# A change to a kernel

A Trainium2 kernel in raw Bass. Each change is traced through the code before it is run; then its result is given, and at the end why.

## The inputs

From the reference program:

~~~python
kernel_name = 'mk_conv_preact_d2_conv_nchw512_r2_324dd7'
~~~

The reference program's inputs, by name, type and shape:

~~~text
x: float32 [4, 256, 32, 32]
L0_conv_h_qkv_w: float32 [256, 384]
L0_conv_h_proj_w: float32 [128, 128]
L0_conv_h_proj_b: float32 [128]
L0_conv_l_q_w: float32 [256, 128]
L0_conv_l_kv_w: float32 [256, 256]
L0_conv_l_proj_w: float32 [128, 128]
L0_conv_l_proj_b: float32 [128]
L1_conv_weight: float32 [256, 256, 3, 3]
L1_conv_bias: float32 [256]
L1_conv_mask_weight: float32 [256]
L1_conv_filter: float32 [256, 1]
~~~

## The kernel

This version passes the check below. Parts that the changes do not touch are left out, as marked.

~~~python
from contextlib import ExitStack
import concourse.bass as bass
from concourse import mybir
F32 = mybir.dt.float32
F32R = mybir.dt.float32r
I32 = mybir.dt.int32
ALU = mybir.AluOpType
ACT = mybir.ActivationFunctionType
AX_X = mybir.AxisListType.X
P = 128
B, C, H, W = 4, 256, 32, 32
KT = C // P
HW = H * W
WS = 2
NW = WS * WS
HG, WG = H // WS, W // WS
G = HG * WG
HALF = 512
HEADS, HD = 4, 32
SCALE = HD ** -0.5
MT = G // P
LT = HEADS * MT
SC = 3 * HD
SM = SC + 2
NB = HW // P
TAPS = 9
POS = 4
ROWS = 3
WT = W // 2
RING = 3
GROUP = 8
EPS = 1e-5
ROUND = 12582912.0
MAGIC = 0x5F3759DF
IX_SUM = float(W * H * (H + 1) // 2)
LIN = 2.0 / (H - 1)
C_ID, C_GRP, C_HEAD, C_ONE = 0, P, 2 * P, 2 * P + HD
C_IX = C_ONE + HD
C_POS = C_IX + H
C_ALL = C_POS + H
SEL_COLS = NW * P
WQ, WK, WV, WLQ, WLK, WLV = (P * i for i in range(6))
WCOLS = 6 * P
SPLITS = (slice(WLQ, WLK), slice(WLK, WCOLS), slice(WQ, WLQ))
LA_SLOT = (0, 1, 2, 0, 1, 2, 0, 1)
ST_SLOT = (0, 1, 0, 1, 1, 0, 2, 1)
PB_SLOT = (0, 1, 0, 2)
V_SUM, V_DIFF, V_LEFT, V_RIGHT = range(POS)
EVENTS = KT * POS
POS_MM = KT * ROWS * 3
OUT_MM = POS * POS_MM
CONV_MM = KT * OUT_MM
ROW_ORDER = ((0, -1, 1), (-1, 1, 0))
LAST_ORDER = tuple((o, pos) for phase in range(2) for o in range(KT) for pos in range(2 * phase, 2 * phase + 2))
LAST_STORE = [max(LAST_ORDER.index((o, pos)) for pos in range(POS)) + 1 for o in range(KT)]
RAW_TAPS = TAPS * C
EARLY = 8
REST = (4, 3, 5, 3, 4, 8)
FRONT = (0, 0, 0, 0, 8, 5, 5, 5, 5, 5, 6, 10, 23)
WARM = (5, 0, 0, 0, 0, 0, 6, 1, 2, 4, 4)
N_GN, N_MASK, N_SOFT, N_POOL, N_BLOCKS, N_FOLD = 20, 17, 7, 4, 3, 4
GN_SENT, SOFT_READ = 4, 2
def wait_count(eng, sem, n):
    if not (isinstance(n, int) and n <= 0):
        eng.wait_ge(sem, n)
class Chain:
    def __init__(self, eng, sem, length, image):
        self.eng, self.sem, self.base, self.length, self.n = eng, sem, image * length, length, 0
    def __call__(self, ins):
        self.n += 1
        ins.then_inc(self.sem, 1)
        if self.n < self.length:
            self.eng.wait_ge(self.sem, self.base + self.n)
def build(nc, x, wqkv, whp, wlp, bh, bl, cw, cb, mw, filt, consts, selectors, out):
    with ExitStack() as ctx:
        def sb(name, shape, dt=F32):
            return ctx.enter_context(nc.sbuf_tensor(name, shape, dt))
        def sem(name):
            return ctx.enter_context(nc.semaphore(name))
        xy = sb("xy", [P, RING * KT * HW])
        cst = sb("cst", [P, C_ALL])
        sel = sb("sel", [P, NW, P], F32R)
        w_hi = sb("w_hi", [P, KT, WCOLS], F32R)
        w_lo = sb("w_lo", [P, KT, WCOLS], F32R)
# ... lines 85 to 90 left out
        xn = sb("xn", [P, KT, HW])
        p_w = sb("p_w", [P, HW], F32R)
        pool_hi, pool_lo = [p_w[:, i * KT * G:(i + 1) * KT * G].rearrange("p (k g) -> p k g", k=KT) for i in range(2)]
        q_w = sb("q_w", [P, HW])
        k_w = sb("k_w", [P, HW])
        v_w = sb("v_w", [P, HW])
        qs = sb("qs", [P, HEADS, HW], F32R)
        ks = sb("ks", [P, HEADS, G], F32R)
        lv = sb("lv", [P, MT, P])
        probs_at = nc.sbuf_base
        probs = sb("probs", [P, LT, HW])
        qk = probs[:, LT - NW:LT, :]
        xn_hi, xn_lo = [nc.alloc_sbuf_tensor_at(name, [P, KT, HW], F32R, offset=probs_at + (LT - NW + i * KT) * HW * 4)
# ... lines 104 to 123 left out
        mv = [sb(f"mv{i}", [P, KT, 2]) for i in range(2)]
# ... lines 125 to 129 left out
        cps = ctx.enter_context(nc.psum_tensor("cps", [P, 2, HALF], F32))
        slot = [ctx.enter_context(nc.psum_tensor(f"slot{i}", [P, 2, HALF], F32)) for i in range(3)]
# ... lines 132 to 140 left out
        gn_c = [sem("gn1_c"), sem("gn2_c")]
# ... lines 142 to 159 left out
        pb_pe, pv_ready = sem("pb_pe"), sem("pv_ready")
        pv_pool, pv_dve = sem("pv_pool"), sem("pv_dve")
        st_pe, st_exp = sem("st_pe"), sem("st_exp")
# ... lines 163 to 170 left out
        def img(b, k, lo=0, n=HW):
            at = (b % RING) * KT * HW + k * HW + lo
            return xy[:, at:at + n]
        def run(step):
            for b in range(B):
                step(b, b == 0, b == B - 1)
        @block.sync
        def _(sp):
            def load(b):
                for k in range(KT):
                    sp.dma_start(img(b, k), x[b, k]).then_inc(x_in[b] if b else x_in[0][k], 16)
            load(0)
            sp.dma_start(cst[:], consts).then_inc(cst_in, 16)
            for c0, src in zip((WQ, WLQ, WLK), wqkv):
                for k in range(KT):
# ... lines 186 to 189 left out
            def store(b, o):
                sp.wait_ge(conv_out, b * EVENTS + (LAST_STORE[o] if b == B - 1 else (o + 1) * POS))
                sp.dma_start(out[b, o], img(b, o)).then_inc(out_done, 16)
            def stack(b):
                def queries(part, parts, half, done):
                    n = slice(half * HALF, (half + 1) * HALF)
                    sp.dma_start(qs[HD * part:HD * (part + 1), :, n].bitcast(F32),
                                 parts[:, n].bitcast(F32)).then_inc(done, 16)
                def keys(part, parts):
                    sp.dma_start(ks[HD * part:HD * (part + 1)].bitcast(F32), parts.bitcast(F32)).then_inc(stacked, 16)
                sp.wait_ge(lq_act, b + 1)
                queries(0, lq_hi, 0, stacked)
# ... lines 202 to 211 left out
            def stack_maxima(b):
                sp.wait_ge(lm_dve, (b + 1) * 2)
                for i, t in enumerate((lm_hi, lm_lo)):
                    sp.dma_start(qs[SC + i:SC + i + 1].bitcast(F32), t.bitcast(F32)).then_inc(max_stacked, 16)
            def step(b, first, last):
                if not first:
                    store(b - 1, 0)
                if not last:
                    stack(b + 1)
                    stack_maxima(b + 1)
                if not first:
                    store(b - 1, 1)
                if b + RING - 1 < B and not first:
                    sp.wait_ge(out_done, b * KT * 16)
                    load(b + RING - 1)
# ... lines 227 to 236 left out
        CONST_LOADS = 8 * 16
        STACK, STACK_LATE, MAX_STACK = 6 * 16, 3 * 16, 2 * 16
        @block.gpsimd
        def _(pool):
            def mask_sum_of(k):
                nc.gpsimd.tensor_tensor(mask[:, k].rearrange("p (h w) -> p h w", h=H),
                                        rw[:, k, 0].unsqueeze(2).to_broadcast([P, H, W]),
                                        rw[:, k, 1].unsqueeze(1).to_broadcast([P, H, W]),
                                        ALU.add).then_inc(msum, 1)
            def mask_sum(b, pooled):
                pool.wait_ge(mask_c, (b + 1) * N_MASK)
                pool.wait_ge(pool_c, pooled * N_POOL)
                for k in range(KT):
                    mask_sum_of(k)
            def products(b):
                for j in range(NW):
                    nc.gpsimd.tensor_tensor(
                        qk[:, j].rearrange("p (n w) -> p n w", n=NW),
                        q_w[:].rearrange("p (n w) -> p n w", n=NW),
                        k_w[:, j * G:(j + 1) * G].unsqueeze(1).to_broadcast([P, NW, G]),
                        ALU.mult).then_inc(prod_ready, 1)
# ... lines 258 to 260 left out
                def link(ins, wait):
                    ins.then_inc(cw_split, 1)
                    if wait:
                        pool.wait_ge(cw_split, done + wait)
                def high(pos, tap):
                    return nc.gpsimd.tensor_scalar(cw_hi[:, k, pos], taps[:, tap], 1.0, 0.0, ALU.mult, ALU.add)
                def low(pos, tap):
                    return nc.gpsimd.tensor_tensor(cw_lo[:, k, pos], taps[:, tap], cw_hi[:, k, pos].bitcast(F32),
                                                   ALU.subtract)
# ... lines 270 to 284 left out
            def step(b, first, last):
                pool.wait_ge(proj_pe, b * 5 + 5)
                pool.wait_ge(qkv_sb, b * 3 + 2)
                wait_count(pool, mask_c, b * N_MASK)
                products(b)
                if first:
                    conv_weights(0, 1)
                    conv_weights(1, 0)
                    conv_weights(1, 1)
                else:
                    mask_sum(b - 1, b + 1)
                    pool.wait_ge(pv_ready, b * NW + 2)
                    nc.gpsimd.tensor_tensor(pv[0], pv[0], pv[1], ALU.add).then_inc(pv_pool, 1)
            nc.gpsimd.memset(l_max[:], 0.0).then_inc(zeroed, 1)
            pool.wait_ge(w_split, 1)
            for i, cols in enumerate(SPLITS):
                if i == 1:
                    pool.wait_ge(gn_c[0], N_GN)
                nc.gpsimd.tensor_tensor(w_lo[:, :, cols], raw_w[:, :, cols], w_hi[:, :, cols].bitcast(F32),
                                        ALU.subtract).then_inc(w_split, 1)
# ... lines 305 to 313 left out
        def _(act):
            def scaled(b, k, t):
                src = img(b, k).rearrange("p (hg a wg b) -> p a b hg wg", hg=HG, a=WS, wg=WG, b=WS)
                dst = t[:, k].rearrange("p (a b hg wg) -> p a b hg wg", a=WS, b=WS, hg=HG)
                for a in range(WS):
                    last = nc.scalar.activation(dst[:, a], src[:, a], ACT.Identity,
                                                bias=gn[0][:, 6, k:k + 1], scale=gn[0][:, 5, k:k + 1])
                return last
            def normalise_first():
                act.wait_ge(gn_c[0], N_GN)
                for k in range(KT):
                    scaled(0, k, xn_hi).then_inc(xhi_ready, 1)
            def normalise(b):
                act.wait_ge(gn_c[0], (b + 1) * N_GN)
                act.wait_ge(xlo_ready, b * KT)
                act.wait_ge(pool_c, b * N_POOL)
                act.wait_ge(pv_dve, b * 2)
                for k in range(KT):
                    scaled(b, k, xn).then_inc(xn_ready, 1)
                act.wait_ge(lpv_pe, b)
                for k in range(KT):
                    act.wait_ge(xn_ready, b * KT + k + 1)
                    nc.scalar.copy(xn_hi[:, k], xn[:, k]).then_inc(xhi_ready, 1)
            def projections(b, first):
                wait_count(act, lpv_pe, b)
                act.wait_ge(proj_pe, b * 5 + 1)
                nc.scalar.copy(lq_hi, flat[0]).then_inc(lq_act, 1)
                act.wait_ge(proj_pe, b * 5 + 2)
                if first:
                    act.wait_ge(w_split, 1 + len(SPLITS))
                nc.scalar.copy(lk_hi, slot[1][:, 0, 0:G]).then_inc(lk_act, 1)
                nc.scalar.activation(lv[:].rearrange("p a b -> p (a b)"), slot[1][:, 1, 0:MT * P], ACT.Copy,
                                     scale=1.0 / NW).then_inc(lk_act, 1)
                wait_count(act, y_ready, b * KT)
                for i, (src, dst) in enumerate(((flat[2], q_w), (flat[0], k_w), (flat_cps if first else flat[1], v_w))):
                    act.wait_ge(proj_pe, b * 5 + i + 3)
                    nc.scalar.copy(dst[:], src).then_inc(qkv_sb, 1)
            def normalise_y_of(b, k):
                nc.scalar.activation(xn[:, k], img(b, k), ACT.Identity, bias=gn[1][:, 6, k:k + 1],
                                     scale=gn[1][:, 5, k:k + 1]).then_inc(yn_ready, 1)
            def normalise_y(b, normalised):
                act.wait_ge(gn_c[1], (b + 1) * N_GN)
                act.wait_ge(xlo_ready, normalised * KT)
                act.wait_ge(pool_c, normalised * N_POOL)
                for k in range(KT):
                    normalise_y_of(b, k)
            def rectify(b, k):
                act.wait_ge(masked, b * KT + k + 1)
                nc.scalar.activation(xn[:, k], mask[:, k], ACT.Relu).then_inc(relu, 1)
            def conv_high(b, phase):
                wait_count(act, conv_pe, (b - 1) * EVENTS + POS + 2 * (phase + 1))
                for k in range(KT):
                    act.wait_ge(v_f32, b * POS + phase * KT + k + 1)
                    conv_high_of(k, phase)
            def conv_high_of(k, phase):
                nc.scalar.copy(v_hi[:, k, 2 * phase:2 * phase + 2].rearrange("p a b -> p (a b)"),
                               mask[:, k]).then_inc(v_act, 1)
            def exp_scores(b, tiles):
                for i in tiles:
                    act.wait_ge(st_pe, b * LT + i + 1)
                    nc.scalar.activation(probs[:, i], flat[ST_SLOT[i]], ACT.Exp, scale=SCALE / NW)\
                        .then_inc(st_exp, 1)
            def step(b, first, last):
                if first:
                    act.wait_ge(w_in, 3 * KT * 16)
                    nc.scalar.copy(w_hi[:], raw_w).then_inc(w_split, 1)
                    normalise_first()
                projections(b, first)
                if not first:
                    normalise_y(b - 1, b + 1)
                    rectify(b - 1, 0)
                act.wait_ge(ssum_pe, b + 1)
                nc.scalar.copy(q_w[:], flat_cps if first else flat[0]).then_inc(ssum_sb, 1)
                if not first:
                    rectify(b - 1, 1)
                act.wait_ge(soft_c, b * N_SOFT + SOFT_READ)
                nc.scalar.activation(s_exp, s_exp, ACT.Exp, scale=SCALE).then_inc(sexp, 1)
                if not first:
                    conv_high(b - 1, 0)
                exp_scores(b, range(2))
                if not first:
                    conv_high(b - 1, 1)
                exp_scores(b, range(2, LT - NW))
                act.wait_ge(pt_pe, b + 1)
                nc.scalar.copy(p_w[:], flat[2]).then_inc(pt_act, 1)
                exp_scores(b, range(LT - NW, LT))
                if not last:
                    normalise(b + 1)
            run(step)
            for k in range(KT):
                act.wait_ge(gn_last[k], N_GN)
                normalise_y_of(B - 1, k)
            for k in range(KT):
                rectify(B - 1, k)
                for phase in range(2):
                    act.wait_ge(conv_pe, (B - 2) * EVENTS + POS + 2 * (phase + 1))
                    act.wait_ge(v_f32, (B - 1) * POS + k * 2 + phase + 1)
                    conv_high_of(k, phase)
        def last_bank(o, pos):
            return ((slot[0], slot[1]), (cps, slot[2]))[o][pos // 2][:, pos % 2]
        @block.vector
        def _(dve):
            class Statistics:
                def __init__(self, b, i, tiles=range(KT), done=None, sums=None, to=2):
                    self.b, self.i, self.tiles = b, i, tiles
                    self.at = slice(tiles[0], tiles[-1] + 1)
                    self.link = Chain(dve, gn_c[i], N_GN, b) if done is None else Chain(dve, done, N_GN, 0)
                    self.sums, self.sums_of = (gn_pe[i], b + 1) if sums is None else (sums, 1)
                    self.to = to
                def of_channels(self):
                    link, s, m, g, at = self.link, st[self.i], mv[self.i], gn[self.i], self.at
                    for k in self.tiles:
                        if self.b == 0 and self.i == 0:
                            dve.wait_ge(x_in[0][k], 16)
                        for half in range(2):
                            last = nc.vector.bn_stats(s[:, k, half], img(self.b, k, half * HALF, HALF))
                    link(last)
                    nc.vector.memset(g[:, 7, at], 0.0)
# ... lines 432 to 435 left out
                    link(nc.vector.tensor_tensor(m[:, at, 1], m[:, at, 1], g[:, 2, at], ALU.add))
                def of_groups(self):
                    dve.wait_ge(self.sums, self.sums_of)
                    n = len(self.tiles)
                    src = slot[self.to][:, 0, 0:2 * n].rearrange("p (k s) -> p s k", s=2)
                    self.link(nc.vector.tensor_copy(gn[self.i][:, 0:2, self.at], src))
                def scale_and_bias(self):
                    link, g = self.link, gn[self.i][:, :, self.at]
                    link(nc.vector.tensor_tensor(g[:, 2], g[:, 0], g[:, 0], ALU.mult))
                    link(nc.vector.scalar_tensor_tensor(g[:, 3], g[:, 1], EPS, g[:, 2], ALU.add, ALU.subtract))
                    link(nc.vector.tensor_scalar(g[:, 4], g[:, 3], -0.5, None, ALU.mult))
                    link(nc.vector.tensor_scalar(g[:, 7].bitcast(I32), g[:, 3].bitcast(I32), 1, None,
                                                 ALU.logical_shift_right))
                    link(nc.vector.tensor_scalar(g[:, 5].bitcast(I32), g[:, 7].bitcast(I32), -1.0, float(MAGIC),
                                                 ALU.mult, ALU.add))
                    for _ in range(3):
                        link(nc.vector.tensor_tensor(g[:, 7], g[:, 5], g[:, 5], ALU.mult))
                        link(nc.vector.tensor_tensor(g[:, 7], g[:, 7], g[:, 4], ALU.mult))
                        link(nc.vector.scalar_tensor_tensor(g[:, 5], g[:, 7], 1.5, g[:, 5], ALU.add, ALU.mult))
                    link(nc.vector.scalar_tensor_tensor(g[:, 6], g[:, 0], -1.0, g[:, 5], ALU.mult, ALU.mult))
                    assert link.n == N_GN
            def split_input(b, tiles=range(KT)):
                wait_count(dve, proj_pe, b * 5)
                for k in tiles:
                    dve.wait_ge(xhi_ready, b * KT + k + 1)
                    dve.wait_ge(xn_ready, b * KT + k + 1)
                    nc.vector.tensor_tensor(xn_lo[:, k], xn[:, k], xn_hi[:, k].bitcast(F32),
                                            ALU.subtract).then_inc(xlo_ready, 1)
            def pooling(b):
                link = Chain(dve, pool_c, N_POOL, b)
                link(nc.vector.tensor_tensor(pool_t, xn[:, :, 0:2 * G], xn[:, :, 2 * G:4 * G], ALU.add))
                link(nc.vector.tensor_tensor(pool_s, pool_t[:, :, 0:G], pool_t[:, :, G:2 * G], ALU.add))
                link(nc.vector.tensor_copy(pool_hi[:], pool_s))
                link(nc.vector.tensor_tensor(pool_lo[:], pool_s, pool_hi[:].bitcast(F32), ALU.subtract))
# ... lines 470 to 520 left out
            def masked_image(b, k):
                dve.wait_ge(msum, b * KT + k + 1)
                dve.wait_ge(yn_ready, b * KT + k + 1)
                nc.vector.scalar_tensor_tensor(mask[:, k], mask[:, k], -1.0, xn[:, k], ALU.max,
                                               ALU.mult).then_inc(masked, 1)
            def made(b, k, phase):
                return b * POS + (k * 2 + phase if b == B - 1 else phase * KT + k)
# ... lines 528 to 544 left out
            def conv_low(b, k, phase):
                dve.wait_ge(v_act, made(b, k, phase) + 1)
                part = slice(2 * phase, 2 * phase + 2)
                nc.vector.tensor_tensor(v_lo[:, k, part].rearrange("p a b -> p (a b)"), mask[:, k],
                                        v_hi[:, k, part].rearrange("p a b -> p (a b)").bitcast(F32),
                                        ALU.subtract).then_inc(v_dve, 1)
            def query_lo(b):
                dve.wait_ge(lq_act, b + 1)
                nc.vector.tensor_tensor(lq_lo, flat[0], lq_hi.bitcast(F32), ALU.subtract).then_inc(lq_dve, 1)
            def key_lo(b):
                dve.wait_ge(lk_act, b * 2 + 2)
                nc.vector.tensor_tensor(lk_lo, slot[1][:, 0, 0:G], lk_hi.bitcast(F32), ALU.subtract).then_inc(lk_dve, 1)
            def maxima(b, blocks):
                for n in blocks:
                    dve.wait_ge(la_pe, b * NB + n + 1)
                    nc.vector.tensor_reduce(l_max[:, bass.ds(n, HEADS, step=NB)],
                                            flat[LA_SLOT[n]].rearrange("p (h m) -> p h m", h=HEADS), AX_X, ALU.max,
                                            negate=True).then_inc(la_max, 1)
            def maxima_parts(b):
                dve.wait_ge(lmt_pe, b + 1)
                rows = slot[2][0:NB * HEADS, 0, 0:P]
                nc.vector.tensor_copy(lm_hi, rows).then_inc(lm_dve, 1)
                dve.wait_ge(lm_dve, b * 2 + 1)
                nc.vector.tensor_tensor(lm_lo, rows, lm_hi.bitcast(F32), ALU.subtract).then_inc(lm_dve, 1)
            def window_softmax(b):
# ... lines 570 to 580 left out
                link(nc.vector.tensor_tensor(e, e, s_hi, ALU.subtract))
            def conv_result(b, events):
                for e in events:
                    o, pos = divmod(e, POS)
                    dve.wait_ge(conv_pe, b * EVENTS + e + 1)
                    if pos >= 2:
                        dve.wait_ge(conv_out, b * EVENTS + o * POS + (V_DIFF, V_SUM)[pos - 2] + 1)
                    y = img(b, o).rearrange("p (m two) -> p two m", two=2)[:, (1, 0, 0, 1)[pos]]
                    if pos < 2:
                        ins = nc.vector.scalar_tensor_tensor(y, cps[:, pos], cbias[:, o:o + 1], y, ALU.add, ALU.add)
                    else:
                        ins = nc.vector.scalar_tensor_tensor(y, cps[:, pos - 2], (1.0, -1.0)[pos - 2], y, ALU.mult,
                                                             ALU.add)
                    ins.then_inc(conv_out, 1)
            def residual(b, k, s):
                dve.wait_ge(out_pe, b * 2 + k + 1)
                y = img(b, k).rearrange("p (hg a wg b) -> p a b hg wg", hg=HG, a=WS, wg=WG, b=WS)
                for n in range(NW):
                    dst = y[:, n // WS, n % WS]
                    last = nc.vector.scalar_tensor_tensor(
                        dst, flat[s][:, n * G:(n + 1) * G].rearrange("p (hg wg) -> p hg wg", hg=HG),
                        bias[:, k:k + 1], dst, ALU.add, ALU.add)
                last.then_inc(y_ready, 1)
            def carry():
                nc.vector.memset(idle[:], 0.0)
            def masks(b):
                dve.wait_ge(y_ready, (b + 1) * KT)
                carry()
                stats = Statistics(b, 1)
                stats.of_channels()
                line_sums(b)
                stats.of_groups()
                stats.scale_and_bias()
            def front(b, older=None, first=False):
                def older_result(e):
                    if older is not None:
                        conv_result(older, (POS + e,))
                query_lo(b)
                key_lo(b)
# ... lines 620 to 622 left out
                maxima(b, range(6))
                older_result(V_SUM)
                maxima(b, range(6, NB))
                maxima_parts(b)
                older_result(V_DIFF)
                if not first:
                    for k in range(KT):
                        masked_image(b - 1, k)
                    conv_tiles(b - 1, 0, 0)
                window_softmax(b)
                if not first:
                    conv_tiles(b - 1, 1, 0)
                older_result(V_LEFT)
                if not first:
                    for k in range(KT):
                        conv_low(b - 1, k, 0)
                    for k in range(KT):
                        conv_tiles(b - 1, k, 1)
                older_result(V_RIGHT)
                if not first:
                    for k in range(KT):
                        conv_low(b - 1, k, 1)
            def step(b, first, last):
                late = b + 1 == RING
                stats = Statistics(b + 1, 0)
                def next_statistics():
                    if not last:
                        dve.wait_ge(x_in[b + 1], KT * 16)
                        stats.of_channels()
                if not late:
                    next_statistics()
                for j in range(NW):
                    if j == 2:
                        if not first:
                            conv_result(b - 1, (V_SUM,))
                        if late:
                            next_statistics()
                        if not last:
                            stats.of_groups()
                    dve.wait_ge(pb_pe, b * NW + j + 1)
                    nc.vector.tensor_tensor(
                        pv[j].rearrange("p (n w) -> p n w", n=NW),
                        flat[PB_SLOT[j]].rearrange("p (n w) -> p n w", n=NW),
                        v_w[:, j * G:(j + 1) * G].unsqueeze(1).to_broadcast([P, NW, G]),
                        ALU.mult).then_inc(pv_ready, 1)
                dve.wait_ge(pv_ready, (b + 1) * NW)
                if first:
                    nc.vector.tensor_tensor(pv[0], pv[0], pv[1], ALU.add).then_inc(pv_pool, 1)
                nc.vector.tensor_tensor(pv[2], pv[2], pv[3], ALU.add).then_inc(pv_dve, 1)
                dve.wait_ge(pv_dve, b * 2 + 1)
                dve.wait_ge(pv_pool, b + 1)
                nc.vector.tensor_tensor(q_w[:], pv[0], pv[2], ALU.add).then_inc(pv_dve, 1)
                if not last:
                    stats.scale_and_bias()
                if not first:
                    conv_result(b - 1, (V_DIFF,))
                link = Chain(dve, blocks_c, N_BLOCKS, b)
                blocks = v_w[:].rearrange("p (n c) -> p n c", c=HD)
                inv = s_den[:].rearrange("p n h -> p (n h)")
                if last:
                    residual(b, 0, 1)
                    dve.wait_ge(y_ready, B * KT - 1)
                    half[0].of_channels()
                for i in range(2):
                    h = slice(i * HALF, (i + 1) * HALF)
                    dve.wait_ge(lden_pe, b * 2 + i + 1)
                    ins = nc.vector.transpose(v_w[:, h], flat[2][:, h])
                link(ins)
                link(nc.vector.reciprocal(inv, blocks[:, :, 0]))
                link(nc.vector.transpose(blocks, inv.unsqueeze(2).to_broadcast([P, HW // HD, HD])))
                if not last:
                    residual(b, 0, 1)
                dve.wait_ge(blocks_c, (b + 1) * N_BLOCKS)
                dve.wait_ge(lpv_pe, b + 1)
                nc.vector.tensor_tensor(k_w[:], flat[0], v_w[:], ALU.mult).then_inc(lnorm, 1)
                if last:
                    half[0].of_groups()
                    half[0].scale_and_bias()
                    residual(b, 1, 2)
                    last_front()
                    return
                split_input(b + 1)
                residual(b, 1, 2)
                pooling(b + 1)
                if not first:
                    conv_result(b - 1, (V_LEFT, V_RIGHT))
                front(b + 1, None if first else b - 1)
            half = [Statistics(B - 1, 1, range(k, k + 1), gn_last[k], gn_last_pe[k], k + 1) for k in range(KT)]
            def last_front():
                b, older = B - 1, B - 2
                dve.wait_ge(y_ready, B * KT)
                half[1].of_channels()
                conv_result(older, (V_LEFT, V_RIGHT))
                line_sums(b, slice(0, 1), mask_last[0])
                mask_parts(b, slice(0, 1), mask_last[0])
                conv_result(older, (POS + V_SUM,))
                half[1].of_groups()
                half[1].scale_and_bias()
                masked_image(b, 0)
                conv_result(older, (POS + V_DIFF,))
                conv_tiles(b, 0, 0)
                line_sums(b, slice(1, 2), mask_last[1])
                conv_low(b, 0, 0)
                conv_tiles(b, 0, 1)
                conv_result(older, (POS + V_LEFT, POS + V_RIGHT))
                conv_low(b, 0, 1)
                mask_parts(b, slice(1, 2), mask_last[1])
# ... lines 730 to 753 left out
            stats.scale_and_bias()
            dve.wait_ge(gn_c[0], N_GN)
            for k in range(KT):
                src = img(0, k).rearrange("p (hg a wg b) -> p a b hg wg", hg=HG, a=WS, wg=WG, b=WS)
# ... lines 758 to 764 left out
            dve.wait_ge(c_in, CONST_LOADS)
            nc.vector.tensor_copy(sel[:].rearrange("p a b -> p (a b)"), raw_sel).then_inc(w_ready, 1)
            nc.vector.memset(ks[SC:SM].bitcast(F32), 1.0).then_inc(ones, 1)
            nc.vector.scalar_tensor_tensor(mwf[:, 2], mwf[:, 1], 1.0, mwf[:, 0], ALU.is_equal,
                                           ALU.mult).then_inc(w_ready, 1)
# ... lines 770 to 776 left out
        def _(pe):
            def mm(dst, lhsT, rhs, start, stop):
                return nc.tensor.matmul(dst, lhsT, rhs, start=start, stop=stop)
            def split_mm(dst, lhsT, rhs, start=True, stop=True):
                mm(dst, lhsT[0], rhs[0], start, False)
                mm(dst, lhsT[0], rhs[1], False, False)
                return mm(dst, lhsT[1], rhs[0], False, stop)
            def halves(i):
                return slice(i * HALF, (i + 1) * HALF)
            class Convolution:
                def __init__(self, b, at=0):
                    self.b, self.at = b, at
                def more(self, n):
                    b = self.b
                    for i in range(self.at, min(self.at + n, CONV_MM)):
                        o, m = divmod(i, OUT_MM)
                        pos, m = divmod(m, POS_MM)
                        k, m = divmod(m, POS_MM // KT)
                        row, part = divmod(m, 3)
                        dy = ROW_ORDER[k][row]
                        begin, end = m == 0 and k == 0, m == POS_MM // KT - 1 and k == KT - 1
                        if m == 0 and o == 0 and pos in (V_SUM, V_LEFT):
                            pe.wait_ge(v_act, b * POS + pos + k + 1)
                            pe.wait_ge(v_dve, b * POS + pos + k + 1)
                        if begin:
                            wait_count(pe, conv_out, b * EVENTS + o * POS + pos - 1)
                        y0, y1 = max(0, -dy), min(H, H - dy)
                        ins = nc.tensor.matmul(cps[:, pos % 2, y0 * WT:y1 * WT],
                                               (cw_hi, cw_hi, cw_lo)[part][:, k, pos, dy + 1, o * P:(o + 1) * P],
                                               (v_hi, v_lo, v_hi)[part][:, k, pos, (y0 + dy) * WT:(y1 + dy) * WT],
                                               start=begin and pos < 2, stop=end, skip_group_check=pos >= 2)
                        if end:
                            ins.then_inc(conv_pe, 1)
                    self.at += n
            def keep_warm(n):
                for _ in range(n):
                    mm(cps[:, 0, 0:C_ALL], cst[:, C_ID:C_ID + P], cst[:, 0:C_ALL], True, True)
            class NoConvolution:
                at = 0
                def more(self, n):
                    pass
            def group_means(b, i):
                pe.wait_ge(gn_c[i], b * N_GN + GN_SENT)
                mm(slot[2][:, 0, 0:2 * KT], cst[:, C_GRP:C_GRP + P], mv[i][:].rearrange("p k s -> p (k s)"),
                   True, True).then_inc(gn_pe[i], 1)
            def group_means_of(k):
                pe.wait_ge(gn_last[k], GN_SENT)
                mm(slot[k + 1][:, 0, 0:2], cst[:, C_GRP:C_GRP + P], mv[1][:, k], True, True).then_inc(gn_last_pe[k], 1)
            def last_convolution(k):
                done = (B - 1) * EVENTS
                for i, (o, pos) in enumerate(LAST_ORDER):
                    if i % POS == 0:
                        pe.wait_ge(v_act, (B - 1) * POS + k * 2 + pos // 2 + 1)
                        pe.wait_ge(v_dve, (B - 1) * POS + k * 2 + pos // 2 + 1)
                    if k == 0 and (o, pos) == (1, V_SUM):
                        pe.wait_ge(conv_out, done)
                    if k == 0 and pos == V_LEFT:
                        pe.wait_ge(gn_last[o], GN_SENT + 1)
                    for m in range(POS_MM // KT):
                        row, part = divmod(m, 3)
                        dy = ROW_ORDER[k][row]
                        y0, y1 = max(0, -dy), min(H, H - dy)
                        ins = nc.tensor.matmul(last_bank(o, pos)[:, y0 * WT:y1 * WT],
                                               (cw_hi, cw_hi, cw_lo)[part][:, k, pos, dy + 1, o * P:(o + 1) * P],
                                               (v_hi, v_lo, v_hi)[part][:, k, pos, (y0 + dy) * WT:(y1 + dy) * WT],
                                               start=k == 0 and m == 0, stop=k == KT - 1 and m == POS_MM // KT - 1)
                    if k == KT - 1:
                        ins.then_inc(conv_pe, 1)
            def project(to, c0, tile_ready=lambda k: None):
                for k in range(KT):
                    tile_ready(k)
                    for i in range(2):
                        last = split_mm(to[:, i], (w_hi[:, k, c0:c0 + P], w_lo[:, k, c0:c0 + P]),
                                        (xn_hi[:, k, halves(i)], xn_lo[:, k, halves(i)]), k == 0, k == KT - 1)
                last.then_inc(proj_pe, 1)
            def pooled_scores(b, i):
                h, t = divmod(i, MT)
                for half in range(2):
                    last = mm(slot[ST_SLOT[i]][:, half], ks[0:SM, h, t * P:(t + 1) * P], qs[0:SM, h, halves(half)],
                              True, True)
                last.then_inc(st_pe, 1)
            def by_head(s, lhsT, ready):
                for half in range(2):
                    for t in range(MT):
                        for h in range(HEADS):
                            last = mm(slot[s][HD * h:HD * (h + 1), half], lhsT(t, h), probs[:, h * MT + t, halves(half)],
                                      t == 0, t == MT - 1)
                    if ready is lden_pe or half == 1:
                        last.then_inc(ready, 1)
            def window_scores(b, to):
                for j in range(NW):
                    pe.wait_ge(prod_ready, b * NW + j + 1)
                    for half in range(2):
                        ins = mm(to[HD * j:HD * (j + 1), half], cst[:, C_HEAD:C_HEAD + HD], qk[:, j, halves(half)],
                                 True, True)
                ins.then_inc(ssum_pe, 1)
            def front(b, conv, first=False):
                starting = not first and isinstance(conv, NoConvolution)
                def tile_ready(k):
                    pe.wait_ge(xhi_ready, b * KT + k + 1)
                    pe.wait_ge(xlo_ready, b * KT + k + 1)
                project(slot[0], WLQ, tile_ready)
                if starting:
                    keep_warm(WARM[10])
# ... lines 881 to 885 left out
                for k in range(KT):
                    split_mm(slot[1][:, 0, 0:G], (w_hi[:, k, WLK:WLK + P], w_lo[:, k, WLK:WLK + P]),
                             (pool_hi[:, k], pool_lo[:, k]), k == 0, k == KT - 1)
                for t in range(MT):
                    m = slice(t * P, (t + 1) * P)
                    for k in range(KT):
                        ins = split_mm(slot[1][:, 1, m], (pool_hi[:, k, m], pool_lo[:, k, m]),
                                       (w_hi[:, k, WLV:WLV + P], w_lo[:, k, WLV:WLV + P]), k == 0, k == KT - 1)
                ins.then_inc(proj_pe, 1)
                if first:
                    pe.wait_ge(w_split, 4)
                else:
                    pe.wait_ge(y_ready, b * KT)
                project(slot[2], WQ)
# ... lines 900 to 911 left out
                for n in range(NB):
# ... lines 913 to 915 left out
                    elif n == 1:
                        if first:
                            pe.wait_ge(lk_act, 2)
                            pe.wait_ge(lk_dve, 1)
                        else:
                            pe.wait_ge(qkv_sb, b * 3 + 3)
                    elif n == 2:
                        if not first:
                            pe.wait_ge(gn_c[1], (b - 1) * N_GN + GN_SENT + 1)
                    else:
                        pe.wait_ge(la_max, b * NB + n - 2)
                    if n == NB // 2:
                        pe.wait_ge(stacked_late, (b + 1) * STACK_LATE)
                    for h in range(HEADS):
                        ins = mm(flat[LA_SLOT[n]][:, h * G:(h + 1) * G], qs[0:SC, h, n * P:(n + 1) * P], ks[0:SC, h],
                                 True, True)
                    ins.then_inc(la_pe, 1)
                    conv.more(FRONT[2 + n])
                    if starting:
                        keep_warm(WARM[1 + n])
                pe.wait_ge(la_max, (b + 1) * NB)
                if first:
                    pe.wait_ge(zeroed, 1)
                nc.tensor.transpose(slot[2][:, 0, 0:P], l_max[:], cst[:, C_ID:C_ID + P]).then_inc(lmt_pe, 1)
                conv.more(FRONT[10])
                if first:
                    pe.wait_ge(qkv_sb, 3)
                window_scores(b, cps if first else slot[0])
                conv.more(FRONT[11])
                pe.wait_ge(ssum_sb, b + 1)
                pe.wait_ge(lm_dve, (b + 1) * 2)
                for n in range(NB):
                    ins = nc.tensor.transpose(slot[2][:, n // 4, (n % 4) * P:(n % 4 + 1) * P],
                                              q_w[:, n * P:(n + 1) * P], cst[:, C_ID:C_ID + P])
                ins.then_inc(stok_pe, 1)
                if first:
                    pe.wait_ge(ones, 1)
                pe.wait_ge(max_stacked, (b + 1) * MAX_STACK)
                for i in range(2):
                    pooled_scores(b, i)
                conv.more(FRONT[12])
                if not first:
                    Convolution(b - 1).more(EARLY)
            def rest(b, first, last):
                conv = NoConvolution() if first else Convolution(b - 1, EARLY)
                conv.more(REST[0])
                for i in range(2, LT - NW):
                    pe.wait_ge(st_exp, b * LT + i - 1)
                    pooled_scores(b, i)
                    conv.more(REST[1])
                pe.wait_ge(soft_c, (b + 1) * N_SOFT)
                for n in range(NB):
                    ins = nc.tensor.transpose(slot[2][:, n // 4, (n % 4) * P:(n % 4 + 1) * P],
                                              s_soft[:, n].rearrange("p j h -> p (j h)"), cst[:, C_ID:C_ID + P])
                ins.then_inc(pt_pe, 1)
                conv.more(REST[2])
                pe.wait_ge(pt_act, b + 1)
                for j in range(NW):
                    if j < 2:
                        pe.wait_ge(st_exp, b * LT + j + 3)
                    elif j == 2:
                        if not last:
                            group_means(b + 1, 0)
                        pe.wait_ge(pv_ready, b * NW + 1)
                    elif not last:
                        pe.wait_ge(gn_c[0], (b + 1) * N_GN + GN_SENT + 1)
                    for half in range(2):
                        ins = mm(slot[PB_SLOT[j]][:, half], sel[:, j], p_w[:, halves(half)], True, True)
                    ins.then_inc(pb_pe, 1)
                    conv.more(REST[3])
                for i in range(LT - NW, LT):
                    if i < LT - 1:
                        pe.wait_ge(pv_ready, b * NW + i - 2)
                    else:
                        pe.wait_ge(st_exp, b * LT + 5)
                    pooled_scores(b, i)
                    conv.more(REST[4])
                def window_out():
                    pe.wait_ge(pv_dve, (b + 1) * 2)
                    for half in range(2):
                        ins = mm(slot[1][:, half], w_out[:, 0], q_w[:, halves(half)], True, True)
                    ins.then_inc(out_pe, 1)
                pe.wait_ge(st_exp, (b + 1) * LT)
                if last:
                    window_out()
                by_head(2, lambda t, h: cst[:, C_ONE:C_ONE + HD], lden_pe)
                if not last:
                    window_out()
                by_head(0, lambda t, h: lv[:, t, HD * h:HD * (h + 1)], lpv_pe)
                if last:
                    pe.wait_ge(y_ready, B * KT - 1)
                    group_means_of(0)
                conv.more(REST[5])
                if first:
                    keep_warm(WARM[9])
                pe.wait_ge(lnorm, b + 1)
                for half in range(2):
                    ins = mm(slot[2][:, half], w_out[:, 1], k_w[:, halves(half)], True, True)
                ins.then_inc(out_pe, 1)
                conv.more(OUT_MM - conv.at)
                return conv
            def step(b, first, last):
                conv = rest(b, first, last)
                if first:
                    pe.wait_ge(cw_ready, 2 * KT)
                if not last:
                    front(b + 1, conv)
                else:
                    conv.more(POS_MM)
                    pe.wait_ge(y_ready, B * KT)
                    group_means_of(1)
                    conv.more(OUT_MM)
            pe.wait_ge(cst_in, 16)
            group_means(0, 0)
            keep_warm(WARM[0])
            pe.wait_ge(w_split, 2)
            pe.wait_ge(gn_c[0], N_GN)
            front(0, NoConvolution(), first=True)
            run(step)
            for k in range(KT):
                last_convolution(k)
def constants():
# ... lines 1038 to 1040 left out
    c[:, C_ID:C_ID + P] = np.eye(P)
    c[:, C_GRP:C_GRP + P] = (p[:, None] // GROUP == p[None] // GROUP) / GROUP
    for h in range(HEADS):
        c[:, C_HEAD + h] = p // HD == h
# ... lines 1045 to 1051 left out
def kernel(x, L0_conv_h_qkv_w, L0_conv_h_proj_w, L0_conv_h_proj_b, L0_conv_l_q_w, L0_conv_l_kv_w, L0_conv_l_proj_w,
# ... lines 1053 to 1070 left out
    t = {n: nc.dram_tensor(n, a.shape, F32, kind="ExternalInput").ap() for n, a in arrays.items()}
    out = nc.dram_tensor("out", (B, KT, P, HW), F32, kind="ExternalOutput").ap()
# ... lines 1073 to 1077 left out
~~~

## The check

Each version is built for the chip and then run in the instruction-level simulator with its race detector on. The run must end, and the outputs must be finite and agree with the reference within bounds. A version can fail by a data race, a semaphore race, a deadlock, NaN or inf, wrong values, a read of memory that it has not written, or a refusal by the build. The simulator fills memory that was never written with NaN and refuses most reads of bytes that still belong to an earlier tile.

## Change 1, to the kernel above

~~~diff
--- before.py
+++ after.py
@@ -43,8 +43,6 @@
 WCOLS = 6 * P
 SPLITS = (slice(WLQ, WLK), slice(WLK, WCOLS), slice(WQ, WLQ))
 LA_SLOT = (0, 1, 2, 0, 1, 2, 0, 1)
-ST_SLOT = (0, 1, 0, 1, 1, 0, 2, 1)
-PB_SLOT = (0, 1, 0, 2)
 V_SUM, V_DIFF, V_LEFT, V_RIGHT = range(POS)
 EVENTS = KT * POS
 POS_MM = KT * ROWS * 3
@@ -55,7 +53,7 @@
 LAST_STORE = [max(LAST_ORDER.index((o, pos)) for pos in range(POS)) + 1 for o in range(KT)]
 RAW_TAPS = TAPS * C
 EARLY = 8
-REST = (4, 3, 5, 3, 4, 8)
+REST = (4, 2, 1, 30)
 FRONT = (0, 0, 0, 0, 8, 5, 5, 5, 5, 5, 6, 10, 23)
 WARM = (5, 0, 0, 0, 0, 0, 6, 1, 2, 4, 4)
 N_GN, N_MASK, N_SOFT, N_POOL, N_BLOCKS, N_FOLD = 20, 17, 7, 4, 3, 4
@@ -371,7 +369,7 @@
             def exp_scores(b, tiles):
                 for i in tiles:
                     act.wait_ge(st_pe, b * LT + i + 1)
-                    nc.scalar.activation(probs[:, i], flat[ST_SLOT[i]], ACT.Exp, scale=SCALE / NW)\
+                    nc.scalar.activation(probs[:, i], flat[i % 2], ACT.Exp, scale=SCALE / NW)\
                         .then_inc(st_exp, 1)
             def step(b, first, last):
                 if first:
@@ -393,10 +391,10 @@
                 exp_scores(b, range(2))
                 if not first:
                     conv_high(b - 1, 1)
-                exp_scores(b, range(2, LT - NW))
+                exp_scores(b, (2,))
                 act.wait_ge(pt_pe, b + 1)
                 nc.scalar.copy(p_w[:], flat[2]).then_inc(pt_act, 1)
-                exp_scores(b, range(LT - NW, LT))
+                exp_scores(b, range(3, LT))
                 if not last:
                     normalise(b + 1)
             run(step)
@@ -644,7 +642,7 @@
                         conv_low(b - 1, k, 1)
             def step(b, first, last):
                 late = b + 1 == RING
-                stats = Statistics(b + 1, 0)
+                stats = Statistics(b + 1, 0, to=1)
                 def next_statistics():
                     if not last:
                         dve.wait_ge(x_in[b + 1], KT * 16)
@@ -652,17 +650,10 @@
                 if not late:
                     next_statistics()
                 for j in range(NW):
-                    if j == 2:
-                        if not first:
-                            conv_result(b - 1, (V_SUM,))
-                        if late:
-                            next_statistics()
-                        if not last:
-                            stats.of_groups()
                     dve.wait_ge(pb_pe, b * NW + j + 1)
                     nc.vector.tensor_tensor(
                         pv[j].rearrange("p (n w) -> p n w", n=NW),
-                        flat[PB_SLOT[j]].rearrange("p (n w) -> p n w", n=NW),
+                        flat[2].rearrange("p (n w) -> p n w", n=NW),
                         v_w[:, j * G:(j + 1) * G].unsqueeze(1).to_broadcast([P, NW, G]),
                         ALU.mult).then_inc(pv_ready, 1)
                 dve.wait_ge(pv_ready, (b + 1) * NW)
@@ -672,7 +663,12 @@
                 dve.wait_ge(pv_dve, b * 2 + 1)
                 dve.wait_ge(pv_pool, b + 1)
                 nc.vector.tensor_tensor(q_w[:], pv[0], pv[2], ALU.add).then_inc(pv_dve, 1)
+                if not first:
+                    conv_result(b - 1, (V_SUM,))
+                if late:
+                    next_statistics()
                 if not last:
+                    stats.of_groups()
                     stats.scale_and_bias()
                 if not first:
                     conv_result(b - 1, (V_DIFF,))
@@ -817,7 +813,7 @@
                     pass
             def group_means(b, i):
                 pe.wait_ge(gn_c[i], b * N_GN + GN_SENT)
-                mm(slot[2][:, 0, 0:2 * KT], cst[:, C_GRP:C_GRP + P], mv[i][:].rearrange("p k s -> p (k s)"),
+                mm(slot[1 if b and i == 0 else 2][:, 0, 0:2 * KT], cst[:, C_GRP:C_GRP + P], mv[i][:].rearrange("p k s -> p (k s)"),
                    True, True).then_inc(gn_pe[i], 1)
             def group_means_of(k):
                 pe.wait_ge(gn_last[k], GN_SENT)
@@ -852,7 +848,7 @@
             def pooled_scores(b, i):
                 h, t = divmod(i, MT)
                 for half in range(2):
-                    last = mm(slot[ST_SLOT[i]][:, half], ks[0:SM, h, t * P:(t + 1) * P], qs[0:SM, h, halves(half)],
+                    last = mm(slot[i % 2][:, half], ks[0:SM, h, t * P:(t + 1) * P], qs[0:SM, h, halves(half)],
                               True, True)
                 last.then_inc(st_pe, 1)
             def by_head(s, lhsT, ready):
@@ -958,46 +954,42 @@
                     Convolution(b - 1).more(EARLY)
             def rest(b, first, last):
                 conv = NoConvolution() if first else Convolution(b - 1, EARLY)
-                conv.more(REST[0])
-                for i in range(2, LT - NW):
+                def scores(i):
                     pe.wait_ge(st_exp, b * LT + i - 1)
                     pooled_scores(b, i)
-                    conv.more(REST[1])
+                def values(j):
+                    wait_count(pe, pv_ready, b * NW + j if j else 0)
+                    for half in range(2):
+                        ins = mm(slot[2][:, half], sel[:, j], p_w[:, halves(half)], True, True)
+                    ins.then_inc(pb_pe, 1)
                 pe.wait_ge(soft_c, (b + 1) * N_SOFT)
                 for n in range(NB):
                     ins = nc.tensor.transpose(slot[2][:, n // 4, (n % 4) * P:(n % 4 + 1) * P],
                                               s_soft[:, n].rearrange("p j h -> p (j h)"), cst[:, C_ID:C_ID + P])
                 ins.then_inc(pt_pe, 1)
-                conv.more(REST[2])
+                conv.more(REST[0])
+                scores(2)
+                conv.more(REST[1])
                 pe.wait_ge(pt_act, b + 1)
-                for j in range(NW):
-                    if j < 2:
-                        pe.wait_ge(st_exp, b * LT + j + 3)
-                    elif j == 2:
-                        if not last:
-                            group_means(b + 1, 0)
-                        pe.wait_ge(pv_ready, b * NW + 1)
-                    elif not last:
-                        pe.wait_ge(gn_c[0], (b + 1) * N_GN + GN_SENT + 1)
-                    for half in range(2):
-                        ins = mm(slot[PB_SLOT[j]][:, half], sel[:, j], p_w[:, halves(half)], True, True)
-                    ins.then_inc(pb_pe, 1)
-                    conv.more(REST[3])
-                for i in range(LT - NW, LT):
-                    if i < LT - 1:
-                        pe.wait_ge(pv_ready, b * NW + i - 2)
-                    else:
-                        pe.wait_ge(st_exp, b * LT + 5)
-                    pooled_scores(b, i)
-                    conv.more(REST[4])
+                for i in range(3, LT):
+                    if i - 3 < NW:
+                        values(i - 3)
+                    conv.more(REST[2])
+                    scores(i)
+                    conv.more(REST[2])
                 def window_out():
                     pe.wait_ge(pv_dve, (b + 1) * 2)
+                    if not last:
+                        pe.wait_ge(gn_c[0], (b + 1) * N_GN + GN_SENT + 1)
                     for half in range(2):
                         ins = mm(slot[1][:, half], w_out[:, 0], q_w[:, halves(half)], True, True)
                     ins.then_inc(out_pe, 1)
                 pe.wait_ge(st_exp, (b + 1) * LT)
                 if last:
                     window_out()
+                else:
+                    group_means(b + 1, 0)
+                pe.wait_ge(pv_ready, (b + 1) * NW)
                 by_head(2, lambda t, h: cst[:, C_ONE:C_ONE + HD], lden_pe)
                 if not last:
                     window_out()
@@ -1005,7 +997,7 @@
                 if last:
                     pe.wait_ge(y_ready, B * KT - 1)
                     group_means_of(0)
-                conv.more(REST[5])
+                conv.more(REST[3])
                 if first:
                     keep_warm(WARM[9])
                 pe.wait_ge(lnorm, b + 1)
~~~

### Trace

1. The hunks in order.
 - Tables: ST_SLOT and PB_SLOT go; REST becomes (4, 2, 1, 30).
 - `exp_scores` reads `flat[i % 2]`; ACT exponentiates tile 2, copies p_w, then takes tiles 3 to 7.
 - DVE step: `Statistics(..., to=1)`; the j == 2 block leaves the pv loop; products read `flat[2]`. V_SUM result, late statistics and `of_groups` move behind the q_w sum.
 - PE: `group_means` for later images writes slot[1] bank 0; `pooled_scores` writes slot[i % 2].
 - `rest` is reordered: transposes first, then scores and selector products (`values`) interleaved; `window_out` gains a gn_c wait; `group_means(b + 1, 0)` moves after the score loop; a pv_ready wait precedes `by_head(2)`; the `conv.more` amounts change.

2. Constants: G = 256, MT = 2, LT = 8, NW = 4, POS_MM = 18, OUT_MM = 72, EVENTS = 8. No use of the two removed tables remains in the printed lines.

3. Score slots. `scores(i)` waits `st_exp >= b*8 + i - 1`, meaning exp of tiles 0 to i-2 is complete. Tile 2 in slot 0 waits for exp 0, tile 3 in slot 1 for exp 1, tile 7 in slot 1 for exp 5. ACT issues the tiles in order and each exp carries its own increment, so each overwritten slot has been read.

4. Does ACT deadlock with PE around p_w? PE: wait soft_c, transposes (pt_pe), scores(2), wait pt_act. ACT: exp 0, exp 1, exp 2 on st_pe b*8+3, wait pt_pe, copy. Softmax needs sexp, which ACT sends before exp 0. No cycle appears in these lines; window_softmax is partly left out.

5. Slot 2 users. Transposes follow soft_c; `values(0)` follows pt_act, so the p_w copy is finished. `values(1)` waits pv_ready b*4+1, `values(2)` b*4+2, `values(3)` b*4+3. `by_head(2)` waits (b+1)*4. Each write follows the DVE read of the previous product. `values(0)` calls wait_count with 0 and skips its wait, which pt_act covers.

6. Slot 1 for the group means. `group_means(b + 1, 0)` comes after `st_exp >= (b+1)*LT`, so tile 7 has been read. `of_groups` waits gn_pe and reads slot[1] through `to=1`. `window_out` then waits `gn_c[0] >= (b+1)*20 + 5`, the link behind that read. Masks keep `to=2`, and `group_means(b, 1)` keeps slot 2, so the pairs agree.

7. The late statistics, b = 2. DVE needs conv_pe for V_SUM of image 1 before `next_statistics`, while PE waits in `group_means(3, 0)` for GN_SENT. The question is whether V_SUM has been issued by then. That requires the convolution count, made next.

8. `conv = Convolution(b - 1, EARLY)` starts at 8. REST[0] gives 12; after scores(2), REST[1] gives 14. The loop i = 3, 4, 5, 6, 7 adds 1 + 1 each: 16, 18, 20, 22, 24. V_SUM ends with index 17, issued in the i = 4 trip. So V_SUM's conv_pe increment precedes `group_means`, and step 7's late statistics can proceed. V_DIFF ends with index 35, which is not issued while `at` is 24.

9. Middle images, b = 1 and 2. After the loop PE runs group_means, `by_head(2)`, `window_out`, `by_head(0)`, then `conv.more(REST[3])`, moving `at` from 24 to 54. Index 36 waits for conv_out of V_SUM, already produced in DVE order. DVE at `conv_result(b - 1, (V_DIFF,))` waits for index 35, and nothing PE needs before that batch comes from DVE after that point: `window_out` needs pv_dve and gn_c +5, both earlier. PE then waits lnorm, which DVE can reach. Finally `conv.more(72 - 54)` issues 18, with no negative argument. These images get through.

10. The last image, b = 3. PE runs `window_out()` early, then `by_head(2)` and `by_head(0)`, then:
 `if last: pe.wait_ge(y_ready, B * KT - 1)` followed by `group_means_of(0)`, and only after these `conv.more(REST[3])`. Thus `at` is still 24 at the y_ready wait for 7.

11. Who brings y_ready to 7? Each `residual` adds one; images 0 to 2 give 6. The seventh is `residual(b, 0, 1)` in DVE step 3. On DVE's in-order queue that sits behind `if not first: conv_result(b - 1, (V_DIFF,))`.

12. That result has b = 2, e = 1 and executes `dve.wait_ge(conv_pe, b * EVENTS + e + 1)`, i.e. 2*8 + 1 + 1 = 18. Images 0 and 1 supplied 16 increments; image 2 has V_SUM only, making 17. The eighteenth is attached to index 35 in `conv.more(REST[3])`, behind PE's y_ready wait. Nothing else before that wait increments conv_pe; `last_convolution` comes later on PE.

13. Is an earlier batch able to supply index 35? The calls before the wait are REST[0], REST[1] and ten of REST[2]; `by_head` and `window_out` contain none. With the old table the count there was 8 + 4 + 2*3 + 5 + 4*3 + 4*4 = 51, past 35, so the old order worked on that margin. The new 24 is 12 matmuls short of issuing index 35.

14. Remaining places. The xn_hi and xn_lo views share probs tiles 4 to 7. `exp_scores` for tile 4 waits for its score matmul, which PE issues after `window_scores`; that matmul's semaphore implies the earlier ones completed, since the Trainium skill's TensorE page states matmuls complete in program order. `pv` and some aliases are declared in omitted lines and are not judged. No race is found in the printed lines for b = 0 to 2.

15. Weighing: the slot rotation is guarded everywhere it is printed. The fault is a fixed two-engine cycle in the last image: PE waits y_ready 7, DVE waits conv_pe 18 before it can produce it. It depends on no timing and is certain on every schedule. The expected failure is a deadlock, with the run stopping in step 3.

Verdict before the run: it deadlocks (chance of passing: 3 in 100).

### Result

The version deadlocked.

~~~text
DeadlockException: Deadlock detected!
simulate(): machine quiescent with 21 timeline(s) still parked — deadlock:
  core 0 I-1458: parked on SemWait { wait: SyncWait { sync_type: semaphore, id: 172, ant_name: Some("conv_pe"), wait_mode: sem_ge_imm, wait_value: Some(18), wait_reg: None }, receive_overhead_ns: 7 }
  core 0 I-154: parked on SemWait { wait: SyncWait { sync_type: semaphore, id: 173, ant_name: Some("conv_out"), wait_mode: sem_ge_imm, wait_value: Some(20), wait_reg: None }, receive_overhead_ns: 0 }
  core 0 I-255: parked on SemWait { wait: SyncWait { sync_type: semaphore, id: 124, ant_name: Some("mask_last0"), wait_mode: sem_ge_imm, wait_value: Some(17), wait_reg: None }, receive_overhead_ns: 35 }
[cut]
~~~

## Trying a fix

Steps 10 to 13 found this fault. I-1458, parked on `conv_pe` 18, is the `V_DIFF` wait of step 12; `conv_out` 20 matches `store(2, 0)`, a follower; the `mask_last0` wait is likely a follower too. Index 35 must be issued before PE waits for `y_ready` 7.

~~~diff
--- before.py
+++ after.py
@@ -995,8 +995,8 @@
                     window_out()
                 by_head(0, lambda t, h: lv[:, t, HD * h:HD * (h + 1)], lpv_pe)
+                conv.more(REST[3])
                 if last:
                     pe.wait_ge(y_ready, B * KT - 1)
                     group_means_of(0)
-                conv.more(REST[3])
                 if first:
                     keep_warm(WARM[9])
~~~

The batch now issues indices 24 to 53 before the `y_ready` wait, so index 35 brings `conv_pe` to 18. Index 36 needs only `conv_out` 17, which DVE gives before it waits for 18; index 54, which needs `conv_out` 18, stays outside. The other images keep their order and every convolution count is unchanged. The remaining risk is a race in the reordered slots, or in aliases on left-out lines, that the deadlock hid. Chance of passing: 89 in 100.

The patched version passed the check.

The run confirms that issuing the batch before the `y_ready` wait ends the deadlock, and no hidden race appeared; it was not run on a chip. The patch cures the fault and gives up `group_means_of(0)` ahead of that batch. The last image's `V_DIFF` result could instead go behind `half[0].of_channels()` (not run); directly behind `residual(b, 0, 1)` would not do, because `group_means_of(0)` waits for `gn_last[0]`, which `half[0].of_channels()` raises. "Index 36 needs only `conv_out` 17" is false: `v_act` and `v_dve` are awaited too. ACT raises the first in `conv_high(2, 1)` and DVE the second in `front(3)`, ahead of its wait for 18, so the order still holds.

## Why change 1 failed

The rule comes from the code: TensorE and the Vector engine each run an in-order stream, so whatever one must receive before it can supply a wait has to be issued ahead of that wait on the other. Before the change the REST batches had brought the count to 51 by the `y_ready` wait, past index 35, and nothing else protected these lines. A chip would hang too (not run).

The trace in hindsight. The trace's forecast was right. Steps 10 to 13 decided it, and the pass of the patched version, which moves one batch ahead of one wait, bears them out. TensorE's own wait is not in the visible part of the message. The recounts hold: 51 in the old order, 12 short in the new, 54 and 18 for the middle images. Step 4 set aside the left-out part of `window_softmax` and step 14 the omitted declarations; the passing run shows no fault in either.

To carry over. When interleaved matmul batches are resized or moved, recount for the last iteration, whose order differs, how many are issued before each TensorE wait, and compare that with what the engine supplying the wait must first receive.
